# Attention pipeline: more steps of the next head started early, and the value products regrouped around the head boundary

A Trainium2 kernel in raw Bass, reviewed for correctness before it was run.

## The reference

~~~python
import numpy as np
import jax
import jax.numpy as jnp
def _softmax(x, axis=-1):
    return jax.nn.softmax(x, axis=axis)
def _gelu(x):
    return jax.nn.gelu(x, approximate=True)
def _silu(x):
    return jax.nn.silu(x)
def _sigmoid(x):
    return jax.nn.sigmoid(x)
def _layernorm(x, axis=-1, eps=1e-05):
    m = jnp.mean(x, axis=axis, keepdims=True)
    v = jnp.var(x, axis=axis, keepdims=True)
    return (x - m) / jnp.sqrt(v + eps)
def _scatter_add(tgt, idx, src, axis=0):
    return tgt.at[idx].add(src)
def _segment_sum(src, seg, n):
    return jax.ops.segment_sum(src, seg, n)
kernel_name = 'mk_decoder_postln_d1_seqx_r8_240588'
def setup_inputs(seed: int=0):
    np.random.seed(seed)
    _w = jnp.asarray
    def _rec_inputs():
        import jax
        import jax.numpy as jnp
        _rk = jax.random.key(seed)
        x = -0.000125 + 0.9999 * jax.random.normal(jax.random.fold_in(_rk, 1), (4, 256, 256), jnp.float32)
        _lenS = 256 - jax.random.randint(jax.random.fold_in(_rk, 7), (4,), 0, max(1, 256 // 4) + 1, jnp.int32)
        _lenS2 = 256 - jax.random.randint(jax.random.fold_in(_rk, 8), (4,), 0, max(1, 256 // 4) + 1, jnp.int32)
        itok_BxS_13_99985 = jax.random.randint(jax.random.fold_in(_rk, 11), (4, 256), 13, 99986, jnp.int32)
        _ctx_2048P = jax.random.normal(jax.random.fold_in(_rk, 12), (4, 16, 256), jnp.float32)
        _ctx_2048c = jax.random.dirichlet(jax.random.fold_in(_rk, 512), 0.3 * jnp.ones((16,), jnp.float32), (4, 256))
        _ctx_2048t = jnp.einsum('bsk,bkd->bsd', _ctx_2048c, _ctx_2048P)
        _ctx_2048t = _ctx_2048t * jax.lax.rsqrt(jnp.mean(jnp.square(_ctx_2048t)) + 1e-12) * 0.953939
        ctx_2048 = 6.82029e-06 + 0.0200006 * (_ctx_2048t + 0.3 * jax.random.normal(jax.random.fold_in(_rk, 612), (4, 256, 256), jnp.float32))
        return (x, itok_BxS_13_99985, ctx_2048)
    x, itok_BxS_13_99985, ctx_2048 = _rec_inputs()
    def _L0_attn_setup():
        import jax, jax.numpy as jnp
        import numpy as np
        HIDDEN = 256
        HEADS = 16
        HEAD_DIM = HIDDEN // HEADS
        SCALE = 1.0 / np.sqrt(HEAD_DIM).astype(np.float32)
        key = jax.random.key(seed)
        k1, k2, k3, k4, k5 = jax.random.split(key, 5)
        B, QL = (8, 128)
        NB, BS = (32, 128)
        query = jax.random.normal(k1, (B, QL, HIDDEN), dtype=jnp.float32)
        kv_k = jax.random.normal(k2, (NB, BS, HIDDEN), dtype=jnp.float32)
        kv_v = jax.random.normal(k3, (NB, BS, HIDDEN), dtype=jnp.float32)
        Wq = jax.random.normal(k4, (HIDDEN, HIDDEN), dtype=jnp.float32) * (1.0 / np.sqrt(HIDDEN))
        Wo = jax.random.normal(k5, (HIDDEN, HIDDEN), dtype=jnp.float32) * (1.0 / np.sqrt(HIDDEN))
        return {'query': query, 'kv_k': kv_k, 'kv_v': kv_v, 'Wq': Wq, 'Wo': Wo}
    _L0_attn_all = _L0_attn_setup()
    _L0_attn_in = {k: v for k, v in _L0_attn_all.items() if k in ('kv_k', 'kv_v', 'Wq', 'Wo')}
    del _L0_attn_all
    def _L0_xattn_setup():
        import jax, jax.numpy as jnp
        import numpy as np
        B, S, D = (4, 512, 256)
        E = 4
        F = 1024 // E
        VOCAB = 12500
        key = jax.random.key(seed)
        k1, k2, k3, k4, k5 = jax.random.split(key, 5)
        hidden_states = jax.random.normal(k1, (B, S, D), dtype=jnp.float32)
        token_ids = jax.random.randint(k2, (B, S), 0, VOCAB, dtype=jnp.int64)
        Wg = jax.random.normal(k3, (E, F, D), dtype=jnp.float32) * 0.02
        Wu = jax.random.normal(k4, (E, F, D), dtype=jnp.float32) * 0.02
        Wd = jax.random.normal(k5, (E, D, F), dtype=jnp.float32) * 0.02
        return {'hidden_states': hidden_states, 'token_ids': token_ids, 'Wg': Wg, 'Wu': Wu, 'Wd': Wd}
    _L0_xattn_all = _L0_xattn_setup()
    _L0_xattn_in = {k: v for k, v in _L0_xattn_all.items() if k in ()}
    del _L0_xattn_all
    def _L0_ffn_setup():
        import jax, jax.numpy as jnp
        import numpy as np
        HIDDEN = 256
        FFN = 176
        N_EXPERTS = 64
        TOP_K = 6
        N_SHARED = 2
        SHARED_FFN = FFN * N_SHARED
        ROUTED_SCALING = 1.0
        EPS = 1e-20
        def _moe_forward(x, gate_w, w_gate_up, w_down, ws_gate_up, ws_down):
            T = x.shape[0]
            logits = jnp.einsum('th,eh->te', x.astype(jnp.float32), gate_w.astype(jnp.float32))
            scores = jax.nn.softmax(logits, axis=-1)
            topk_w, topk_ids = jax.lax.top_k(scores, TOP_K)
            topk_w = topk_w / (jnp.sum(topk_w, axis=-1, keepdims=True) + EPS)
            topk_w = topk_w * ROUTED_SCALING
            comb = jnp.zeros((T, N_EXPERTS), dtype=x.dtype)
            comb = comb.at[jnp.arange(T)[:, None], topk_ids].add(topk_w.astype(x.dtype))
            gu = jnp.einsum('th,efh->tef', x, w_gate_up)
            g, u = (gu[..., :FFN], gu[..., FFN:])
            act = jax.nn.silu(g) * u
            act = act * comb[:, :, None]
            routed = jnp.einsum('tef,ehf->th', act, w_down)
            sgu = jnp.einsum('th,fh->tf', x, ws_gate_up)
            sg, su = (sgu[..., :SHARED_FFN], sgu[..., SHARED_FFN:])
            shared = jnp.einsum('tf,hf->th', jax.nn.silu(sg) * su, ws_down)
            return routed + shared
        key = jax.random.key(seed)
        k0, k1, k2, k3, k4, k5 = jax.random.split(key, 6)
        hidden_states = jax.random.normal(k0, (1, 32, HIDDEN), dtype=jnp.float32)
        gate_w = jax.random.normal(k1, (N_EXPERTS, HIDDEN), dtype=jnp.float32) * 0.05
        w_gate_up = jax.random.normal(k2, (N_EXPERTS, 2 * FFN, HIDDEN), dtype=jnp.float32) * 0.02
        w_down = jax.random.normal(k3, (N_EXPERTS, HIDDEN, FFN), dtype=jnp.float32) * 0.02
        ws_gate_up = jax.random.normal(k4, (2 * SHARED_FFN, HIDDEN), dtype=jnp.float32) * 0.02
        ws_down = jax.random.normal(k5, (HIDDEN, SHARED_FFN), dtype=jnp.float32) * 0.02
        return {'hidden_states': hidden_states, 'gate_w': gate_w, 'w_gate_up': w_gate_up, 'w_down': w_down, 'ws_gate_up': ws_gate_up, 'ws_down': ws_down}
    _L0_ffn_all = _L0_ffn_setup()
    _L0_ffn_in = {k: v for k, v in _L0_ffn_all.items() if k in ('gate_w', 'w_gate_up', 'w_down', 'ws_gate_up', 'ws_down')}
    del _L0_ffn_all
    return {'x': x, 'itok_BxS_13_99985': itok_BxS_13_99985, 'ctx_2048': ctx_2048, 'L0_attn_kv_k': _L0_attn_in['kv_k'], 'L0_attn_kv_v': _L0_attn_in['kv_v'], 'L0_attn_Wq': _L0_attn_in['Wq'], 'L0_attn_Wo': _L0_attn_in['Wo'], 'L0_ffn_gate_w': _L0_ffn_in['gate_w'], 'L0_ffn_w_gate_up': _L0_ffn_in['w_gate_up'], 'L0_ffn_w_down': _L0_ffn_in['w_down'], 'L0_ffn_ws_gate_up': _L0_ffn_in['ws_gate_up'], 'L0_ffn_ws_down': _L0_ffn_in['ws_down']}
def reference(x, itok_BxS_13_99985, ctx_2048, L0_attn_kv_k, L0_attn_kv_v, L0_attn_Wq, L0_attn_Wo, L0_ffn_gate_w, L0_ffn_w_gate_up, L0_ffn_w_down, L0_ffn_ws_gate_up, L0_ffn_ws_down):
    import jax
    import jax.numpy as jnp
    def _L0_attn_ref(query, kv_k, kv_v, Wq, Wo):
        import jax, jax.numpy as jnp
        import numpy as np
        HIDDEN = 256
        HEADS = 16
        HEAD_DIM = HIDDEN // HEADS
        SCALE = 1.0 / np.sqrt(HEAD_DIM).astype(np.float32)
        B, QL, _ = query.shape
        NB, BS, _ = kv_k.shape
        KV = NB * BS
        Q = (query @ Wq.T).reshape(B, QL, HEADS, HEAD_DIM)
        K = kv_k.reshape(KV, HEADS, HEAD_DIM)
        V = kv_v.reshape(KV, HEADS, HEAD_DIM)
        scores = jnp.einsum('bqhd,khd->bhqk', Q, K) * SCALE
        attn = jax.nn.softmax(scores, axis=-1)
        out = jnp.einsum('bhqk,khd->bqhd', attn, V).reshape(B, QL, HIDDEN)
        return out @ Wo.T
    def _L0_xattn_ref(hidden_states, token_ids, Wg, Wu, Wd):
        import jax, jax.numpy as jnp
        import numpy as np
        B, S, D = (4, 512, 256)
        E = 4
        F = 1024 // E
        VOCAB = 12500
        tokens_per_expert = VOCAB // E
        tid = jnp.clip(token_ids, 0, VOCAB - 1)
        expert_ids = jnp.minimum(tid // tokens_per_expert, E - 1)
        out = jnp.zeros_like(hidden_states)
        for e in range(E):
            g = jax.nn.silu(jnp.einsum('bsd,fd->bsf', hidden_states, Wg[e]))
            u = jnp.einsum('bsd,fd->bsf', hidden_states, Wu[e])
            y = jnp.einsum('bsf,df->bsd', g * u, Wd[e])
            out = jnp.where((expert_ids == e)[..., None], y, out)
        return out
    def _L0_ffn_ref(hidden_states, gate_w, w_gate_up, w_down, ws_gate_up, ws_down):
        import jax, jax.numpy as jnp
        import numpy as np
        HIDDEN = 256
        FFN = 176
        N_EXPERTS = 64
        TOP_K = 6
        N_SHARED = 2
        SHARED_FFN = FFN * N_SHARED
        ROUTED_SCALING = 1.0
        EPS = 1e-20
        def _moe_forward(x, gate_w, w_gate_up, w_down, ws_gate_up, ws_down):
            T = x.shape[0]
            logits = jnp.einsum('th,eh->te', x.astype(jnp.float32), gate_w.astype(jnp.float32))
            scores = jax.nn.softmax(logits, axis=-1)
            topk_w, topk_ids = jax.lax.top_k(scores, TOP_K)
            topk_w = topk_w / (jnp.sum(topk_w, axis=-1, keepdims=True) + EPS)
            topk_w = topk_w * ROUTED_SCALING
            comb = jnp.zeros((T, N_EXPERTS), dtype=x.dtype)
            comb = comb.at[jnp.arange(T)[:, None], topk_ids].add(topk_w.astype(x.dtype))
            gu = jnp.einsum('th,efh->tef', x, w_gate_up)
            g, u = (gu[..., :FFN], gu[..., FFN:])
            act = jax.nn.silu(g) * u
            act = act * comb[:, :, None]
            routed = jnp.einsum('tef,ehf->th', act, w_down)
            sgu = jnp.einsum('th,fh->tf', x, ws_gate_up)
            sg, su = (sgu[..., :SHARED_FFN], sgu[..., SHARED_FFN:])
            shared = jnp.einsum('tf,hf->th', jax.nn.silu(sg) * su, ws_down)
            return routed + shared
        B, S, H = hidden_states.shape
        x = hidden_states.reshape(-1, H)
        out = _moe_forward(x, gate_w, w_gate_up, w_down, ws_gate_up, ws_down)
        return out.reshape(B, S, H)
    x = _layernorm(x + _L0_attn_ref(x, L0_attn_kv_k, L0_attn_kv_v, L0_attn_Wq, L0_attn_Wo), axis=-1)
    x = _layernorm(x + _L0_xattn_ref(x, itok_BxS_13_99985, ctx_2048, ctx_2048, ctx_2048), axis=-1)
    x = _layernorm(x + _L0_ffn_ref(x, L0_ffn_gate_w, L0_ffn_w_gate_up, L0_ffn_w_down, L0_ffn_ws_gate_up, L0_ffn_ws_down), axis=-1)
    return x
_drawn_inputs = setup_inputs
def setup_inputs(seed=0):
    import zlib
    import numpy as np
    out = dict(_drawn_inputs(seed))
    spreads = {}
    factors = {'L0_ffn_gate_w': 8.0,
     'L0_ffn_w_gate_up': 8.0,
     'L0_ffn_w_down': 8.0,
     'L0_ffn_ws_gate_up': 2.846,
     'L0_ffn_ws_down': 2.839}
    for name, (base, spread) in spreads.items():
        noise = np.random.default_rng([zlib.crc32(name.encode()), seed]).standard_normal(out[name].shape)
        drawn = base * np.exp(spread * noise) if base else spread * noise
        out[name] = jnp.asarray(drawn.astype(out[name].dtype))
    for name, factor in factors.items():
        out[name] = (out[name] * factor).astype(out[name].dtype)
    return out
~~~

## The kernel before

This version passed the check below.

Parts that the change does not touch are left out, as marked.

~~~python
import numpy as np
import concourse.bass as bass
from concourse import mybir
from contextlib import ExitStack
F32 = mybir.dt.float32
BF16 = mybir.dt.bfloat16
I32 = mybir.dt.int32
U32 = mybir.dt.uint32
ALU = mybir.AluOpType
ACT = mybir.ActivationFunctionType
AX = mybir.AxisListType
P = 128
T, D = 1024, 256
DC = D // P
QT = T // P
HEADS, HD = 16, 16
KV = 4096
KT = KV // P
SCALE = 1.0 / 4.0
EPS = 1e-5
GROUPS = [(0, 0), (0, 1), (0, 2), (1, 0), (1, 1), (2, 0)]
RUNS = [(0, 3), (1, 2), (2, 1)]
ROWS = len(GROUPS) * HD
MROWS = 3
RING = 4
AHEAD = 3
HALF = 512
PAIRS = QT * KV // 1024
FIRST_PAIRS = 6
STEPS = 2 * KT
ROWS_AT = (STEPS - 4, STEPS - 1)
STARTED = 3
SLOTS = 4
SG = STEPS // 4
CHS = [1024, 512]
E1 = 4
F1 = 256
VOCAB = 12500
def attention(nc, ctx, a, oT, keep):
    sb = lambda name, shape, dt: ctx.enter_context(nc.sbuf_tensor(name, shape, dt))
    pb = lambda name, shape: ctx.enter_context(nc.psum_tensor(name, shape, F32))
    sem = lambda name: ctx.enter_context(nc.semaphore(name))
    flat = oT[:, :, :].rearrange("p h t -> p (h t)")
    taken = [0]
    def early(*shape):
        size = int(np.prod(shape))
        view = flat[:, taken[0]:taken[0] + size]
        taken[0] += size
        if len(shape) > 1:
            view = view.rearrange("p (a n) -> p a n", a=shape[0])
        return view
    def early_bf16(*shape):
        size = int(np.prod(shape))
        view = flat[:, taken[0]:taken[0] + size // 2].bitcast(BF16)
        taken[0] += size // 2
        names = {2: ("p (a n) -> p a n", {"a": shape[0]}),
                 3: ("p (a b n) -> p a b n", {"a": shape[0], "b": shape[1] if len(shape) > 2 else 1})}
        return view.rearrange(names[len(shape)][0], **names[len(shape)][1])
    xT = early(DC, T)
    wqT = early(DC, D)
    kstack = [sb(f"kstack{b}", [ROWS + MROWS, KV], BF16) for b in range(RING)]
    qstack = [sb(f"qstack{b}", [ROWS + MROWS, T], BF16) for b in range(RING)]
    ksrc = [[early(CHS[0]) for i in range(4)], [sb(f"ksrc{i}", [P, CHS[1]], F32) for i in range(2)]]
    kres = [[early(CHS[0]) for i in range(2)], [sb(f"kres{i}", [P, CHS[1]], F32) for i in range(2)]]
    kpart = [[early_bf16(3, CHS[0]) for i in range(3)], [sb(f"kpart{i}", [P, 3, CHS[1]], BF16) for i in range(2)]]
    qpart = early_bf16(4, 3, HALF)
    vstage = [sb(f"vstage{b}", [P, KT, HD], F32) for b in range(2)]
    vpad = [sb(f"vpad{b}", [P, KT, 32], F32) for b in range(2)]
    weights = sb("weights", [P, SLOTS, 4, HALF], F32)
    wflat = weights[:, :, :, :].rearrange("p a b n -> p (a b n)")
    keep = dict(keep, ids=wflat[:, 0:T].bitcast(I32), idf=wflat[:, T:2 * T],
                ge=wflat[:, 2 * T:5 * T].rearrange("p (e t) -> p e t", e=3))
    mx4 = sb("mx4", [P, QT, 4], F32)
    mres = sb("mres", [P, QT], F32)
    mres2 = sb("mres2", [P, QT], F32)
    m3 = sb("m3", [P, QT, 3], BF16)
    ident = sb("ident_bf", [P, P], BF16)
    zero = sb("zero", [P, KT * HD], F32)
    Mb = pb("Mb", [P, 2, 1024])
    Sb = pb("Sb", [P, 3, HALF])
    Ob = pb("Ob", [P, HALF])
    Qb = [Mb[:, 0, 0:HALF], Mb[:, 1, 0:HALF], Sb[:, 0, :], Sb[:, 1, :]]
    kparts = nc.dram_tensor("kparts", [3, D, KV], BF16, kind="Internal").ap()
    qparts = nc.dram_tensor("qparts", [3, D, T], BF16, kind="Internal").ap()
    s_x = sem("s_x")
    s_ksrc = [[sem(f"s_ksrc{c}{i}") for i in range(len(ksrc[c]))] for c in range(DC)]
    s_q = sem("s_q")
    s_hm = sem("s_hm")
    s_rl = sem("s_rl")
    s_kp = sem("s_kp")
    s_kpo = sem("s_kpo")
    s_qw = sem("s_qw")
    s_kw = [[sem(f"s_kw{c}{i}") for i in range((4, 2)[c])] for c in range(DC)]
    s_qfirst = sem("s_qfirst")
    s_first = [sem(f"s_first{i}") for i in range(4)]
    s_zero = sem("s_zero")
    s_const = sem("s_const")
    s_stack = [sem(f"s_stack{b}") for b in range(RING)]
    s_vload = [sem(f"s_vload{b}") for b in range(2)]
    s_v = sem("s_v")
    s_mx = sem("s_mx")
    s_mred = sem("s_mred")
    s_mch = sem("s_mch")
    s_mid = sem("s_mid")
    s_m3 = sem("s_m3")
    s_mt = sem("s_mt")
    s_qm = sem("s_qm")
    s_st = sem("s_st")
    s_exp = sem("s_exp")
    s_pv = sem("s_pv")
    s_ot = sem("s_ot")
    s_ids = sem("s_ids")
    block = ctx.enter_context(nc.Block())
    LOADED = 2 * len(RUNS) * 16
    NCHS = [KV // ch for ch in CHS]
    UNITS = [("k", 0), ("k", 1), ("q", 0), ("q", 1)] + [("k", i) for i in range(2, NCHS[0])] + [("q", 2), ("q", 3)]
    def unit(u):
        kind, i = UNITS[u]
        if kind == "q":
            return Qb[i], kres[0][u % 2][:, 0:HALF], [qpart[:, i, part, :] for part in range(3)]
        return ksrc[0][i], kres[0][u % 2], [kpart[0][i % 3][:, part, :] for part in range(3)]
    TURNS = [(0, 0)] + [turn for u in range(len(UNITS)) for turn in ((u + 1, 0), (u, 1)) if turn[0] < len(UNITS)]
    nth_turn = {turn: n + 1 for n, turn in enumerate(TURNS)}
    RING_OF = [(kind, k) for n in range(STEPS)
               for kind, k in [("row", half) for half in range(2) if ROWS_AT[half] == n] + [("block", n)]]
    def bank(kind, k):
        return RING_OF.index((kind, k)) % 3
    LAST_BANKS = [Sb[:, n, :] for n in range(3)] + [Mb[:, n // 2, n % 2 * HALF:(n % 2 + 1) * HALF] for n in range(4)]
    def block_bank(n, last):
        return LAST_BANKS[n % len(LAST_BANKS)] if last else Sb[:, bank("block", n), :]
    def bank_free(h, kind, k):
        at = RING_OF.index((kind, k)) - 3
        kind, k = RING_OF[at]
        before = at < 0
        if kind == "row":
            return s_qm, 2 * (h - before) + 3 + k
        return s_exp, STEPS * (h - before) + k + 1
    @block.sync
    def _(sp):
        def load_chunk(c, i):
            buffers = len(ksrc[c])
            if i >= buffers:
                sp.wait_ge(s_kp, i - buffers + 1)
            sp.dma_start(ksrc[c][i % buffers][:, :], a["kT"][:, c, i * CHS[c]:(i + 1) * CHS[c]]
                         ).then_inc(s_ksrc[c][i % buffers], 16)
        def store_chunk(c, i):
            if c == 0:
                sp.wait_ge(s_rl, nth_turn[UNITS.index(("k", i)), 1])
            else:
                sp.wait_ge(s_kp, i + 1)
            sp.dma_start(kparts[:, c * P:(c + 1) * P, i * CHS[c]:(i + 1) * CHS[c]].rearrange("a p n -> p a n"),
                         kpart[c][i % (3, 2)[c]][:, :, :]).then_inc(s_kw[c][i % (4, 2)[c]], 16)
        def store_q(n):
            sp.wait_ge(s_rl, nth_turn[UNITS.index(("q", n)), 1])
            c, half = n // 2, n % 2
            sp.dma_start(qparts[:, c * P:(c + 1) * P, half * HALF:(half + 1) * HALF].rearrange("a p n -> p a n"),
                         qpart[:, n, :, :]).then_inc(s_qw, 16)
        def first_stack(i):
            sp.wait_ge(s_kw[0][i], 16)
            keys, row = slice(i * CHS[0], (i + 1) * CHS[0]), 0
            for part, n in RUNS:
                sp.dma_start(kstack[0][row:row + n * HD, keys],
                             kparts[part:part + 1, 0:HD, keys].broadcast_to([n, HD, CHS[0]])).then_inc(s_first[i], 16)
                row += n * HD
        def load_stack(h, b):
            row = 0
            for part, n in RUNS:
                rows = slice(row, row + n * HD)
                sp.dma_start(kstack[b][rows, :],
                             kparts[part:part + 1, bass.ds(h * HD, HD), :].broadcast_to([n, HD, KV])
                             ).then_inc(s_stack[b], 16)
                sp.dma_start(qstack[b][rows, :],
                             qparts[0:n, bass.ds(h * HD, HD), :]).then_inc(s_stack[b], 16)
                row += n * HD
        def load_v(h, b):
            sp.dma_start(vstage[b][:, :, :], a["v"][bass.ds(h, 1), :, :].rearrange("o p n -> p (o n)")
                         .rearrange("p (k d) -> p k d", k=KT)).then_inc(s_vload[b], 16)
        sp.dma_start(wqT[:, :, :], a["wqT"]).then_inc(s_x, 16)
        load_chunk(0, 0)
        sp.dma_start(xT[:, :, :], a["xT"]).then_inc(s_x, 16)
        for i in range(1, NCHS[0]):
            load_chunk(0, i)
        sp.dma_start(keep["ids"][:, :], a["ids"].rearrange("(o t) -> o t", o=1).broadcast_to([P, T])).then_inc(s_ids, 16)
        load_v(0, 0)
        load_v(1, 1)
        store_chunk(0, 0)
        store_chunk(0, 1)
        store_q(0)
        store_q(1)
        first_stack(0)
        sp.wait_ge(s_qw, 2 * 16)
        row = 0
        for part, n in RUNS:
            sp.dma_start(qstack[0][row:row + n * HD, :], qparts[0:n, 0:HD, :]).then_inc(s_qfirst, 16)
            row += n * HD
        for i in range(1, NCHS[0]):
            if i + 1 < NCHS[0]:
                store_chunk(0, i + 1)
            first_stack(i)
        for h in range(1, AHEAD):
            load_stack(h, h)
        store_q(2)
        store_q(3)
        for i in range(2):
            load_chunk(1, i)
        for i in range(NCHS[1]):
            if i + 2 < NCHS[1]:
# ... lines 208 to 231 left out
    def _(pool):
# ... lines 233 to 258 left out
        def pad_v(h, b, nth, waits):
# ... lines 260 to 263 left out
            nc.gpsimd.tensor_tensor(vpad[b][:, :, 0:HD], vstage[b][:, :, :],
                                    zero[:, :].rearrange("p (k d) -> p k d", k=KT), ALU.add).then_inc(s_v, 1)
        pad_v(0, 0, 1, False)
        pool.wait_ge(s_v, 1)
# ... lines 268 to 291 left out
            pool.wait_ge(s_kp, i + 1)
        for h in range(2, RING):
            pad_v(h, h % 2, h // 2 + 1, True)
        with pool.Fori(1, HEADS // RING) as i:
            for b in range(RING):
                pad_v(RING * i + b, b % 2, 2 * i + b // 2 + 1, True)
    @block.scalar
    def _(act):
        for u, second in TURNS:
            (kind, i), (src, res, part) = UNITS[u], unit(u)
            if second:
                act.wait_ge(s_rl, nth_turn[u, 0])
                nc.scalar.activation(part[1], res[:, :], ACT.Copy).then_inc(s_hm, 1)
            else:
                if kind == "q":
                    act.wait_ge(s_q, i + 1)
                else:
                    act.wait_ge(s_ksrc[0][i], 16)
                    if i >= 3:
                        act.wait_ge(s_kw[0][i - 3], 16)
                nc.scalar.activation(part[0], src[:, :], ACT.Copy).then_inc(s_hm, 1)
        def move_rows(h, b, half):
            act.wait_ge(s_mt, 2 * h + half + 1)
            nc.scalar.activation(qstack[b][ROWS:ROWS + MROWS, half * HALF:(half + 1) * HALF],
                                 Sb[ROWS:ROWS + MROWS, bank("row", half), :], ACT.Copy).then_inc(s_qm, 1)
        def exps(h, first, end, last=False):
            for n in range(first, end):
                g = n // 4
                act.wait_ge(s_st, STEPS * h + n + 1)
                if n % 4 == 0:
                    act.wait_ge(s_pv, SLOTS + SG * h + g - (SLOTS - 1))
                nc.scalar.activation(weights[:, g % SLOTS, n % 4, :], block_bank(n, last), ACT.Exp, scale=SCALE
                                     ).then_inc(s_exp, 1)
        def move_sums(h, half):
            act.wait_ge(s_pv, SLOTS + SG * h + (half + 1) * SG // 2)
            nc.scalar.activation(oT[:, bass.ds(h, 1), half * HALF:(half + 1) * HALF].rearrange("p o n -> p (o n)"),
                                 Ob[:, :], ACT.Copy).then_inc(s_ot, 1)
        def head(h, b, last):
            exps(h, STARTED, KT + STARTED, last)
            move_sums(h, 0)
            exps(h, KT + STARTED, ROWS_AT[0], last)
            if not last:
                move_rows(h + 1, (b + 1) % RING, 0)
            exps(h, ROWS_AT[0], ROWS_AT[1], last)
            if not last:
                move_rows(h + 1, (b + 1) % RING, 1)
            exps(h, ROWS_AT[1], STEPS, last)
            if not last:
                exps(h + 1, 0, STARTED)
            move_sums(h, 1)
        for half in range(2):
            move_rows(0, 0, half)
        exps(0, 0, STARTED)
        with act.Fori(0, HEADS // RING - 1) as i:
            for b in range(RING):
                head(RING * i + b, b, False)
        for h in range(HEADS - RING, HEADS):
            head(h, h % RING, h == HEADS - 1)
    @block.vector
    def _(dve):
        nc.vector.memset(zero[:, :], 0.0).then_inc(s_zero, 1)
        for u, second in TURNS:
            src, res, part = unit(u)
            if second:
                dve.wait_ge(s_hm, nth_turn[u, 1])
                dve.wait_ge(s_rl, nth_turn[u, 0])
                nc.vector.tensor_tensor(part[2], res[:, :], part[1], ALU.subtract).then_inc(s_rl, 1)
            else:
                dve.wait_ge(s_hm, nth_turn[u, 0])
                if u >= 2:
                    dve.wait_ge(s_rl, nth_turn[u - 2, 1])
                nc.vector.tensor_tensor(res[:, :], src[:, :], part[0], ALU.subtract).then_inc(s_rl, 1)
        def link(ins, count):
            ins.then_inc(s_mch, 1)
            dve.wait_ge(s_mch, count)
        CHAIN = 3
        def high_part(h, first):
            if not first:
                dve.wait_ge(s_mt, 2 * h)
            dve.wait_ge(s_mred, PAIRS * (h + 1))
            link(nc.vector.tensor_reduce(mres[:, :], mx4[:, :, :], AX.X, ALU.max), CHAIN * h + 1)
            nc.vector.tensor_copy(m3[:, :, 0], mres[:, :]).then_inc(s_mch, 1)
        def middle_part(h):
            dve.wait_ge(s_mch, CHAIN * h + 2)
            link(nc.vector.tensor_tensor(mres2[:, :], mres[:, :], m3[:, :, 0], ALU.subtract), CHAIN * h + 3)
            nc.vector.tensor_copy(m3[:, :, 1], mres2[:, :]).then_inc(s_mid, 1)
        def low_part(h):
            dve.wait_ge(s_mid, h + 1)
            nc.vector.tensor_tensor(m3[:, :, 2], mres2[:, :], m3[:, :, 1], ALU.subtract).then_inc(s_m3, 1)
        def maxima(h, first, chain):
            for j in range(PAIRS):
                qt, kc = (j % QT, j // QT) if first else (j // 4, j % 4)
                dve.wait_ge(s_mx, PAIRS * h + j + 1)
                nc.vector.tensor_reduce(mx4[:, qt, kc:kc + 1], Mb[:, j % 2, :], AX.X, ALU.max).then_inc(s_mred, 1)
                if chain and j == 0:
                    middle_part(h - 1)
                if chain and j == 1:
                    low_part(h - 1)
            high_part(h, first)
        maxima(0, True, False)
        middle_part(0)
        low_part(0)
        maxima(1, False, False)
        with dve.Fori(0, HEADS // RING - 1) as i:
            for b in range(RING):
                maxima(RING * i + b + 2, False, True)
        for h in range(HEADS - RING + 2, HEADS):
            maxima(h, False, True)
        middle_part(HEADS - 1)
        low_part(HEADS - 1)
    @block.tensor
    def _(pe):
        pe.wait_ge(s_x, 32)
        for n in range(4):
            c, half = n // 2, n % 2
            for k in range(DC):
                last = nc.tensor.matmul(Qb[n], wqT[:, k, c * P:(c + 1) * P],
                                        xT[:, k, half * HALF:(half + 1) * HALF], start=(k == 0), stop=(k == DC - 1))
            last.then_inc(s_q, 1)
        def pair(h, b, j, u, first):
            if u == 0 and not (first and j < 2):
                pe.wait_ge(s_mred, PAIRS * h + j - 1)
            qt, kc = (j % QT, j // QT) if first else (j // 4, j % 4)
            if first and u == 0 and qt == 0:
                pe.wait_ge(s_first[kc], len(RUNS) * 16)
            k0 = kc * 1024 + u * HALF
            last = nc.tensor.matmul(Mb[:, j % 2, u * HALF:(u + 1) * HALF], qstack[b][0:ROWS, qt * P:(qt + 1) * P],
                                    kstack[b][0:ROWS, k0:k0 + HALF], start=True, stop=True)
            if u == 1:
                last.then_inc(s_mx, 1)
        def max_rows(h, half):
            for qt in range(4):
                last = nc.tensor.matmul(Sb[ROWS:ROWS + MROWS, bank("row", half), qt * P:(qt + 1) * P], m3[:, 4 * half + qt, :],
                                        ident[:, :], start=True, stop=True)
            last.then_inc(s_mt, 1)
        def weigh(h, b, g):
            half, s = g // (SG // 2), g % (SG // 2)
            if s == 0:
                if g == 0:
                    pe.wait_ge(s_v, h + 1)
                pe.wait_ge(s_ot, 2 * h + half + 1)
            pe.wait_ge(s_exp, STEPS * h + 4 * g + 4)
            for c in range(4):
                last = nc.tensor.matmul(Ob[32 * c:32 * c + 32, :], vpad[b % 2][:, 4 * s + c, :],
                                        weights[:, g % SLOTS, c, :], start=(s == 0), stop=(s == SG // 2 - 1),
                                        skip_group_check=True)
            last.then_inc(s_pv, 1)
        def steps(h, b, nth, left, first, end):
            for n in range(first, end):
                half, kt = n // KT, n % KT
                if n in ROWS_AT and left >= 1:
                    if n == ROWS_AT[0]:
                        pe.wait_ge(s_m3, h + 2)
                    part = ROWS_AT.index(n)
                    pe.wait_ge(*bank_free(h, "row", part))
                    max_rows(h + 1, part)
                if n % KT == 0:
                    pe.wait_ge(s_qm, 2 * h + half + 1)
                if left < 1 and n >= 3:
                    if n >= len(LAST_BANKS):
                        pe.wait_ge(s_exp, STEPS * h + n - len(LAST_BANKS) + 1)
                elif not (isinstance(h, int) and h == 0 and n < 3):
                    pe.wait_ge(*bank_free(h, "block", n))
                elif n == 1:
                    pe.wait_ge(s_qm, 2)
                nc.tensor.matmul(block_bank(n, left < 1), kstack[b][:, kt * P:(kt + 1) * P],
                                 qstack[b][:, half * HALF:(half + 1) * HALF], start=True, stop=True
                                 ).then_inc(s_st, 1)
                j = n // 2 + FIRST_PAIRS
                if j < PAIRS and left >= 1:
                    pair(h + 1, (b + 1) % RING, j, n % 2, False)
                elif left >= 2:
                    if j == PAIRS and n % 2 == 0:
                        stacked(b + 2, nth)
                    pair(h + 2, (b + 2) % RING, j - PAIRS, n % 2, False)
                if left >= 1 and n >= 5 and n % 4 == 1:
                    weigh(h, b, n // 4 - 1)
                if left < 1 and n >= 8 and n % 4 == 0:
                    weigh(h, b, n // 4 - 2)
        def stacked(b, nth):
            pe.wait_ge(s_stack[b % RING], LOADED * (nth + b // RING - (b % RING == 0)))
        def head(h, b, nth, left):
            steps(h, b, nth, left, STARTED, STEPS)
            if left >= 1:
                b1, nth1 = (b + 1) % RING, nth + (b + 1) // RING
                steps(h + 1, b1, nth1, left - 1, 0, STARTED - 1)
                weigh(h, b, SG - 1)
                steps(h + 1, b1, nth1, left - 1, STARTED - 1, STARTED)
            else:
                weigh(h, b, SG - 2)
                weigh(h, b, SG - 1)
        pe.wait_ge(s_qfirst, len(RUNS) * 16)
        for j in range(PAIRS):
            for u in range(2):
                pair(0, 0, j, u, True)
        pe.wait_ge(s_rl, len(TURNS))
        pe.wait_ge(s_const, 1)
        pe.wait_ge(s_m3, 1)
        for half in range(2):
            max_rows(0, half)
        stacked(1, 1)
        for j in range(FIRST_PAIRS):
            for u in range(2):
                pair(1, 1, j, u, False)
        pe.sem_inc(s_pv, SLOTS)
        pe.sem_inc(s_ot, 1)
        steps(0, 0, 1, 2, 0, STARTED)
        with pe.Fori(0, HEADS // RING - 1) as i:
            for b in range(RING):
                head(RING * i + b, b, i + 1, 2)
        for h in range(HEADS - RING, HEADS):
            head(h, h % RING, h // RING + 1, min(2, HEADS - 1 - h))
def project_and_experts(nc, ctx, oT, keep):
    sb = lambda name, shape, dt: ctx.enter_context(nc.sbuf_tensor(name, shape, dt))
    sem = lambda name: ctx.enter_context(nc.semaphore(name))
    banks = [ctx.enter_context(nc.psum_tensor(f"bank{i}", [P, 2, HALF], F32)) for i in range(4)]
    x, woT, ctxT, mask, ident = (keep[n] for n in ("x", "woT", "ctxT", "mask", "ident"))
    den = sb("den", [P, 4, P], F32)
    rden = sb("rden", [P, P], F32)
    rres = sb("rres", [P, P], F32)
    rpart = sb("rpart", [P, 3, P], BF16)
    rrow = sb("rrow", [3 * HEADS, T], BF16)
    att = sb("att", [P, DC, T], F32)
    stats = sb("stats", [P, QT, 6], F32)
    mv = sb("mv", [P, QT, 2], F32)
    var = sb("var", [P, QT], F32)
    std = sb("std", [P, QT], F32)
    rstd = sb("rstd", [P, QT], F32)
    x1 = sb("x1", [P, QT, D], F32)
    x1T = sb("x1T", [P, DC, T], F32)
    silu = sb("silu", [P, 2, HALF], F32)
    hid = oT[:, 0:E1 * 2, :].rearrange("p (e f) t -> p e f t", f=2)
    xm = oT[:, E1 * 2:E1 * 4, :].rearrange("p (e c) t -> p e c t", c=DC)
    s_den = sem("s_den")
    s_rden = sem("s_rden")
    s_rrow = sem("s_rrow")
    s_u = sem("s_u")
    s_uc = sem("s_uc")
    s_r = sem("s_r")
    s_dch = sem("s_dch")
    s_att = sem("s_att")
    s_proj = sem("s_proj")
    s_sum = sem("s_sum")
    s_var = sem("s_var")
    s_std = sem("s_std")
    s_x1 = sem("s_x1")
    s_tr = sem("s_tr")
    s_x1T = sem("s_x1T")
    s_xm = [sem("s_xmd"), sem("s_xmp")]
    s_z = sem("s_z")
    s_si = sem("s_si")
    s_h = sem("s_h")
    s_y = sem("s_y")
    s_x2 = sem("s_x2")
    block = ctx.enter_context(nc.Block())
    SPREAD = T // P
    def order_of_z():
        for e in range(E1):
            for half in range(2):
                for f in range(2):
                    yield e, half, f
    @block.sync
    def _(sp):
        for g in range(4):
            sp.dma_start(den[:, g, :], oT[32 * g + HD:32 * g + HD + 1, :, :]).then_inc(s_den, 16)
        sp.wait_ge(s_rden, 1)
        for part in range(3):
            sp.dma_start(rrow[part * HEADS:(part + 1) * HEADS, :].rearrange("h (c t) -> h c t", c=SPREAD),
                         rpart[:, part, :]).then_inc(s_rrow, 16)
    @block.gpsimd
    def _(pool):
        for qt in range(QT):
            pool.wait_ge(s_x1T, qt + 1)
            t = slice(qt * P, (qt + 1) * P)
            for e in (2, 3):
                m = mask[:, e, t].rearrange("p (o t) -> p o t", o=1).broadcast_to([P, DC, P])
                nc.gpsimd.tensor_tensor(xm[:, e, :, t], x1T[:, :, t], m, ALU.mult).then_inc(s_xm[1], 1)
                pool.wait_ge(s_xm[1], 2 * qt + e - 1)
    @block.scalar
    def _(act):
        for c in range(DC):
            act.wait_ge(s_u, c + 1)
            nc.scalar.activation(att[:, c, :], banks[c][:, :, :].rearrange("p a n -> p (a n)"), ACT.Copy
                                 ).then_inc(s_uc, 1)
        def root(nth):
            act.wait_ge(s_var, nth)
            nc.scalar.activation(std[:, :], var[:, :], ACT.Sqrt).then_inc(s_std, 1)
        root(1)
        for qt in range(QT):
            act.wait_ge(s_tr, qt + 1)
            nc.scalar.activation(x1T[:, :, qt * P:(qt + 1) * P], banks[2 + qt % 2][:, 0, 0:D]
                                 .rearrange("p (c n) -> p c n", c=DC), ACT.Copy).then_inc(s_x1T, 1)
        for n in range(4 * E1):
            act.wait_ge(s_z, n + 1)
            if n >= 2:
                act.wait_ge(s_h, n - 1)
            nc.scalar.activation(silu[:, n % 2, :], banks[n % 4][:, 0, :], ACT.Silu).then_inc(s_si, 1)
        root(2)
    @block.vector
    def _(dve):
        order = [0]
        def link(ins):
            order[0] += 1
            ins.then_inc(s_dch, 1)
            dve.wait_ge(s_dch, order[0])
        dve.wait_ge(s_den, 64)
        link(nc.vector.tensor_tensor(den[:, 0:2, :], den[:, 0:2, :], den[:, 2:4, :], ALU.add))
        link(nc.vector.tensor_tensor(den[:, 0, :], den[:, 0, :], den[:, 1, :], ALU.add))
        link(nc.vector.reciprocal(rden[:, :], den[:, 0, :]))
        link(nc.vector.tensor_copy(rpart[:, 0, :], rden[:, :]))
        link(nc.vector.tensor_tensor(rres[:, :], rden[:, :], rpart[:, 0, :], ALU.subtract))
        link(nc.vector.tensor_copy(rpart[:, 1, :], rres[:, :]))
        nc.vector.tensor_tensor(rpart[:, 2, :], rres[:, :], rpart[:, 1, :], ALU.subtract).then_inc(s_rden, 1)
        dve.wait_ge(s_uc, DC)
        for n in range(2 * DC):
            half, c = n // DC, n % DC
            t = slice(half * HALF, (half + 1) * HALF)
            dve.wait_ge(s_r, n + 1)
            nc.vector.tensor_tensor(att[:, c, t], banks[2 + c][:, half, :], att[:, c, t], ALU.mult
                                    ).then_inc(s_att, 1)
        def statistics(nth, qt, bank, base):
            nc.vector.tensor_tensor(base, bank, base, ALU.add).then_inc(s_sum, 1)
            dve.wait_ge(s_sum, nth)
            link(nc.vector.bn_stats(stats[:, qt, :], base))
            link(nc.vector.bn_aggr(mv[:, qt, :], stats[:, qt, :]))
        def deviations(nth):
            nc.vector.tensor_scalar(var[:, :], mv[:, :, 1], EPS, None, ALU.add).then_inc(s_var, 1)
            dve.wait_ge(s_std, nth)
            link(nc.vector.reciprocal(rstd[:, :], std[:, :]))
        def normalise(qt, out, base, done):
            nc.vector.tensor_scalar(out, base, mv[:, qt, 0:1], rstd[:, qt:qt + 1], ALU.subtract,
                                    ALU.mult).then_inc(done, 1)
        for qt in range(QT):
            dve.wait_ge(s_proj, qt + 1)
            statistics(qt + 1, qt, banks[qt % 2][:, 0, 0:D], x[:, qt, :])
        deviations(1)
        for qt in range(QT):
            normalise(qt, x1[:, qt, :], x[:, qt, :], s_x1)
        for qt in range(QT):
            dve.wait_ge(s_x1T, qt + 1)
            t = slice(qt * P, (qt + 1) * P)
            for e in (0, 1):
                m = mask[:, e, t].rearrange("p (o t) -> p o t", o=1).broadcast_to([P, DC, P])
                nc.vector.tensor_tensor(xm[:, e, :, t], x1T[:, :, t], m, ALU.mult).then_inc(s_xm[0], 1)
        for n, (e, half, f) in enumerate(order_of_z()):
            dve.wait_ge(s_si, n + 1)
            nc.vector.tensor_tensor(hid[:, e, f, half * HALF:(half + 1) * HALF], banks[n % 4][:, 0, :],
                                    silu[:, n % 2, :], ALU.mult).then_inc(s_h, 1)
        dve.wait_ge(s_x1, QT)
        for qt in range(QT):
            dve.wait_ge(s_y, qt + 1)
            statistics(QT + qt + 1, qt, banks[qt % 2][:, 0, 0:D], x1[:, qt, :])
        deviations(2)
        for qt in range(QT):
            normalise(qt, x[:, qt, :], x1[:, qt, :], s_x2)
    @block.tensor
    def _(pe):
        for c in range(DC):
            for half in range(2):
                for j in range(2):
                    for q in range(4):
                        last = nc.tensor.matmul(banks[c][32 * q:32 * q + 32, half, :], keep["pick"][:, j, :],
                                                oT[:, 8 * c + 2 * q + j, half * HALF:(half + 1) * HALF],
# ... lines 655 to 689 left out
        for qt in range(QT):
            if qt >= 2:
                pe.wait_ge(s_sum, QT + qt - 1)
            for e in range(E1):
                for f in range(2):
                    last = nc.tensor.matmul(banks[qt % 2][:, 0, 0:D], hid[:, e, f, qt * P:(qt + 1) * P],
                                            ctxT[:, e, f, :], start=(e == 0 and f == 0), stop=(e == E1 - 1 and f == 1))
            last.then_inc(s_y, 1)
NE, FFN, TOPK = 64, 176, 6
FC = FFN // 2
SF = 2 * FFN
SFC = SF // FC
UNROLL = 4
TILES = -(-((T * TOPK + NE * (P - 1)) // P) // UNROLL) * UNROLL
ALL = TILES + UNROLL
PICKS = QT * TOPK
ROW = D + NE
FP16 = mybir.dt.float16
def mixture(nc, ctx, a, keep, out):
    sb = lambda name, shape, dt: ctx.enter_context(nc.sbuf_tensor(name, shape, dt))
    pb = lambda name, shape: ctx.enter_context(nc.psum_tensor(name, shape, F32))
    sem = lambda name: ctx.enter_context(nc.semaphore(name))
# ... lines 712 to 777 left out
    A = [pb(f"A{b}", [P, HALF]) for b in range(2)]
    G = [pb(f"G{b}", [P, HALF]) for b in range(2)]
    H = [pb(f"H{b}", [P, HALF]) for b in range(2)]
    Y = [pb(f"Y{b}", [P, HALF]) for b in range(2)]
    count_row, count_col, end_col = A[1][:, 0:NE], A[1][0:NE, NE:NE + 1], A[1][0:NE, NE + 1:NE + 2]
    owner_all, found_at = A[1][:, P:P + ALL], A[1][:, 2 * P:2 * P + ALL]
    SHARED = [(G[0], G[1]), (H[1], A[0])]
    rows = nc.dram_tensor("rows", [T, ROW], F32, kind="Internal").ap()
    sums = [nc.dram_tensor(f"sums{b}", [T + P, D], F32, kind="Internal").ap() for b in range(2)]
# ... lines 787 to 841 left out
    ROUNDS = TILES // UNROLL
    LEAST = T * TOPK // P // UNROLL
    HT = QT // 2
    SPAN = 4
    assert (ROUNDS - LEAST) % SPAN == 0
    def steps(engine, step):
        engine.wait_ge(s_row, 2)
        used = engine.value_load(rounds[0:1, 1:2], min_val=LEAST, max_val=ROUNDS)
# ... lines 850 to 866 left out
    def after(engine, s, value, n, first):
        if not (isinstance(n, int) and n < first):
            engine.wait_ge(s, value)
    @block.sync
    def _(sp):
# ... lines 872 to 887 left out
        def step(n, r):
            sp.wait_ge(s_dn, n + 1)
            sp.sem_inc(s_all, 1)
            load_weights(n + UNROLL, r)
        used = steps(sp, step)
        for r in range(UNROLL):
            sp.wait_ge(s_w[r], 32 * (used + 1))
# ... lines 895 to 910 left out
    def _(pool):
# ... lines 912 to 947 left out
        def step(n, r):
# ... lines 949 to 957 left out
            nc.gpsimd.indirect_dma_start(sums[r % 2], bass.IndirectOffsetOnAxis(ap=dst[r][:, :], axis=0), yt[r][:, :], None,
                                         compute_op=ALU.add).then_inc(s_add[r % 2], 16)
        steps(pool, step)
        for b in range(2):
            pool.wait_ge(s_back[b], 32)
# ... lines 963 to 966 left out
    def _(act):
# ... lines 968 to 1013 left out
        def step(n, r):
# ... lines 1015 to 1018 left out
            put_target(n, r)
        steps(act, step)
        for b in range(2):
            h = slice(b * HT, (b + 1) * HT)
# ... lines 1023 to 1030 left out
    def _(dve):
# ... lines 1032 to 1109 left out
        def step(n, r):
# ... lines 1111 to 1124 left out
            nc.vector.tensor_scalar(yt[r][:, :], Y[b][:, 0:D], wcol[b][:, 0:1], None, ALU.mult).then_inc(s_yc, 1)
        steps(dve, step)
        def sums_of(b):
            dve.wait_ge(s_back[b], 32)
# ... lines 1129 to 1154 left out
    def _(pe):
# ... lines 1156 to 1205 left out
        SOUGHT = {4: (0, 1), 5: (1, 3), 6: (3, TOPK)}
# ... lines 1207 to 1241 left out
        def step(n, r):
# ... lines 1243 to 1256 left out
            last.then_inc(s_dn, 1)
        steps(pe, step)
def program(nc, a, out):
    with ExitStack() as whole:
        def kept(name, shape, dt=F32):
            t = whole.enter_context(nc.sbuf_tensor(name, shape, dt))
            return t[tuple(slice(None) for _ in shape)]
        keep = {
# ... lines 1265 to 1279 left out
            "s_ld": whole.enter_context(nc.semaphore("s_ld")),
        }
        with nc.sbuf_tensor("oT", [P, HEADS, T], F32) as oT:
# ... lines 1283 to 1288 left out
def kernel(x, itok_BxS_13_99985, ctx_2048, L0_attn_kv_k, L0_attn_kv_v, L0_attn_Wq, L0_attn_Wo, L0_ffn_gate_w,
# ... lines 1290 to 1294 left out
    arrays = {
# ... lines 1296 to 1299 left out
        "kT": chunks(np.asarray(L0_attn_kv_k).reshape(KV, D).T),
        "v": np.ascontiguousarray(np.asarray(L0_attn_kv_v).reshape(KT, P, HEADS, HD).transpose(2, 1, 0, 3)
                                  .reshape(HEADS, P, KT * HD)),
        "ids": np.ascontiguousarray(np.asarray(itok_BxS_13_99985).reshape(T)),
        "ctxT": np.ascontiguousarray(np.asarray(ctx_2048).transpose(0, 2, 1).reshape(E1, DC, P, F1)
# ... lines 1305 to 1314 left out
    a = {n: nc.dram_tensor(n + "_in", v.shape, mybir.dt.from_np(v.dtype), kind="ExternalInput").ap()
         for n, v in arrays.items()}
    out = nc.dram_tensor("out", (P, QT, D), F32, kind="ExternalOutput").ap()
# ... lines 1318 to 1321 left out
~~~

## The change

The change lets the scalar engine take five exponentials of the next head, instead of three, before it moves the finished head's sums out of PSUM, so it waits less on the last value product at a head boundary. The first value product of each half, which must follow that move, goes from step 5 of the half to step 7. The last product of a head keeps its place after the next head's second step, and the remaining early steps follow it.

~~~diff
--- before.py
+++ after.py
@@ -28,9 +28,9 @@
 PAIRS = QT * KV // 1024
 FIRST_PAIRS = 6
 STEPS = 2 * KT
 ROWS_AT = (STEPS - 4, STEPS - 1)
-STARTED = 3
+STARTED = 5
 SLOTS = 4
 SG = STEPS // 4
 CHS = [1024, 512]
 E1 = 4
@@ -463,9 +463,9 @@
                 elif left >= 2:
                     if j == PAIRS and n % 2 == 0:
                         stacked(b + 2, nth)
                     pair(h + 2, (b + 2) % RING, j - PAIRS, n % 2, False)
-                if left >= 1 and n >= 5 and n % 4 == 1:
+                if left >= 1 and n >= 5 and (n % KT == 7 or n % 4 == 1 and n % KT != 5):
                     weigh(h, b, n // 4 - 1)
                 if left < 1 and n >= 8 and n % 4 == 0:
                     weigh(h, b, n // 4 - 2)
         def stacked(b, nth):
@@ -473,11 +473,11 @@
         def head(h, b, nth, left):
             steps(h, b, nth, left, STARTED, STEPS)
             if left >= 1:
                 b1, nth1 = (b + 1) % RING, nth + (b + 1) // RING
-                steps(h + 1, b1, nth1, left - 1, 0, STARTED - 1)
+                steps(h + 1, b1, nth1, left - 1, 0, 2)
                 weigh(h, b, SG - 1)
-                steps(h + 1, b1, nth1, left - 1, STARTED - 1, STARTED)
+                steps(h + 1, b1, nth1, left - 1, 2, STARTED)
             else:
                 weigh(h, b, SG - 2)
                 weigh(h, b, SG - 1)
         pe.wait_ge(s_qfirst, len(RUNS) * 16)
~~~

## The check

The check is the build for the chip, then a run in the instruction-level simulator with its race detector on. The run must end, and the outputs must be finite and agree with the reference within bounds. The ways it can end:

A. it passes
B. a data race: two accesses to the same memory (SBUF, PSUM or DRAM) that nothing orders, a PSUM bank conflict among them
C. a semaphore race: a wait that different increments can meet, or an increment or clear that is not ordered with a wait and can change what the wait sees
D. deadlock or hang: instructions wait on each other for ever, whether the build finds the cycle, the simulator stops, or the run times out
E. NaN or inf turns up in an output or on the way
F. wrong values: finite, but they differ from the reference by more than the check allows
G. a read of memory that was never written or still holds another tile's data, or an access out of bounds
H. the build refuses the kernel: no space, an operand or instruction that the hardware rules do not allow, or a check of the builder such as low-precision accumulation
I. the chip stops the program with an error

## The review, before the run

**Order on the tensor engine.** For `left >= 1`, the new condition fires at n = 7, 9, 13, …, 29, 33, 39, 41, …, 61. With `n // 4 - 1` these give groups 0 to 14 once each. Group 15 follows in `head`, after steps 0 and 1 of the next head, as before. The last head keeps its own rule, n = 8, 12, …, 60, plus groups 14 and 15. All 16 groups per head are issued in order.

**Deadlock at the boundary.** The scalar engine now runs exp(h,63), exp(h+1,0..4), then `move_sums(h, 1)`.
- exp(h+1,4) waits for `s_pv` ≥ 16(h+1)+2, which is group 13 of head h, issued at n = 57.
- Step 3 waits for exp 0, and step 4 for exp 1.
- Steps 5, 6 and 7 wait for exps 2, 3 and 4. Group 0 at n = 7 then waits for `s_ot`.
- `move_sums(h, 1)` needs group 15, which needs only exp(h,63).

Nothing here is circular.

**Deadlock in mid-head.** `move_sums(h, 0)` now follows exp 36 and needs group 7, issued at n = 33. Group 8 at n = 39 needs that move, and steps 37 to 39 need exps 34 to 36. In the last head, group 7 is at n = 36 and group 8 at n = 40, which also works.

**`weights` slots and `Ob`.** The slot rule `s_pv` ≥ 16h+g+1 still means the group four earlier is done. `Ob` is read only after its half's groups, and overwritten only after `s_ot`. Both are safe.

**Start-up.** exps(0,0,5) needs `s_pv` ≥ 2 at n = 4, and `pe.sem_inc(s_pv, SLOTS)` supplies 4. Steps 3 and 4 take `bank_free`, which asks for exps 0 and 1. This is safe. The aliases of `weights` (`ids`, `idf`, `ge`) are written by exps in the same order as before; the pool code that uses them is not shown.

**PSUM banks of the last head.** This place deserves the least trust. The tensor engine chooses with `block_bank(n, left < 1)`. Head 14 has `left` = 1, so its early steps of head 15 run with `left` = 0 and use `LAST_BANKS`. Blocks 0 to 2 go to `Sb` banks 0 to 2, block 3 to `Mb[:, 0, 0:512]` and block 4 to `Mb[:, 0, 512:1024]`.

The scalar engine's early exps are `exps(h + 1, 0, STARTED)`. They do not pass `last`, so the default `last=False` holds. Its `block_bank(n, False)` gives `Sb` bank n % 3.

With three early steps the two maps agreed, since n = 0, 1, 2 name the same banks in both. With five they part:
- exp(15,3) reads `Sb[:, 0, :]` while block 3 lies in `Mb`.
- exp(15,4) reads `Sb[:, 1, :]` while block 4 lies in `Mb`.

**What orders those reads.** The tensor engine writes `Sb[:, 0, :]` again at n = 7, after `s_exp` ≥ 64·15 + 7 − 7 + 1 = 961, which is exp(15,0) only. The stray read by exp(15,3) is the one that raises `s_exp` to 964, and it waits only for `s_st` ≥ 964, which is step 3. Step 7's write and that read are therefore unordered both ways.

The same holds for n = 8. It waits for 962 and writes `Sb[:, 1, :]`, while exp(15,4) is number 965. The first wait that covers exp 3 is in group 0, and it comes after step 8's matmul. Steps 3 to 6 wait for nothing.

The Trainium skill's PSUM page says hardware does not arbitrate two engines on one bank and quadrant, so a semaphore must separate them. None does here.

**Values.** The exps for key blocks 3 and 4, first 512 queries of head 15, come from block 0 or 7 and block 1 or 8. The numbers are finite but belong to the wrong keys. The effect is diluted: 256 of 4096 keys, one head of sixteen. The race report should come before any comparison.

**Other checks.** `Mb` is free for the last head, because `max_rows(15)` waited for `s_m3` ≥ 16, after all maxima. Shapes, dtypes and space are unchanged. The stray reads touch written PSUM, so neither NaN nor an unwritten read follows.

Chances: A 4%, B 84%, C 1%, D 2%, E 1%, F 6%, G 1%, H 0.5%, I 0.5%.

Forecast: B.

## The result

The version failed with a data race.

~~~text
PsumBankConflict: PSUM bank conflict (core 0): Activation READ(Sb) and the earlier PE WRITE(Sb) both use PSUM bank 4, partitions 0-31, and nothing orders them: the earlier instruction is PE instruction #3088 and engine Activation is only synchronized with PE instructions through #3084. Two engines may not access one 2048-byte PSUM bank within the same 32-partition quadrant at the same time, reads included and whether or not their bytes overlap (here partitions 0-127 on PE and 0-127 on Activation): the bank is one single-ported RAM per partition and the hardware does not arbitrate. On trn2 the NEFF runs to completion and NRT reports TRAINIUM_NC_ERROR_TYPE_PSUM_COLLISION (NRT_EXEC_COMPLETED_WITH_ERR, code 1004), a colliding read can return corrupted data and a colliding Activation or DVE write is mostly dropped; measured for every pairing of a PE write, an Activation read or write and a DVE read or write in one block, clean across quadrants and across banks. Order the two with a semaphore wait, or put them on different banks. (neuron-cc's scheduler fences such pairs, in a pass concourse does not run; Tile serializes the accesses to each PSUM bank.)
Prior Instruction I-6830 :  PE Matmult wait:S[s_exp]>=961 out=[dt.float32@Sb_set:[[1536, 128], [1, 512]]] in=[dt.bfloat16@qstack3_set:[[1024, 99], [1, 512]], dt.bfloat16@kstack3_set+896:[[4096, 99], [1, 128]]] start_tensor_calc=True stop_tensor_calc=True tile_size=(128, 128) tile_position=(0, 0)  update:S[s_st]++1
Current Instruction I-2480 : ACT Activation wait:S[s_st]>=964 out=[dt.float32@weights_set+1536:[[8192, 128], [1, 512]]] in=[dt.float32@Sb_set:[[1536, 128], [1, 512]], 0, 0.25, 0] func=ActivationFunctionType.Exp  update:S[s_exp]++1
~~~

## The repair

A later version passed the same check. Against the failing version:

~~~diff
--- before.py
+++ after.py
@@ -331,19 +331,19 @@
             move_sums(h, 0)
             exps(h, KT + STARTED, ROWS_AT[0], last)
             if not last:
                 move_rows(h + 1, (b + 1) % RING, 0)
             exps(h, ROWS_AT[0], ROWS_AT[1], last)
             if not last:
                 move_rows(h + 1, (b + 1) % RING, 1)
             exps(h, ROWS_AT[1], STEPS, last)
             if not last:
-                exps(h + 1, 0, STARTED)
+                exps(h + 1, 0, STARTED, isinstance(h, int) and h == HEADS - 2)
             move_sums(h, 1)
         for half in range(2):
             move_rows(0, 0, half)
         exps(0, 0, STARTED)
         with act.Fori(0, HEADS // RING - 1) as i:
             for b in range(RING):
                 head(RING * i + b, b, False)
         for h in range(HEADS - RING, HEADS):
             head(h, h % RING, h == HEADS - 1)
~~~

## Why

**The fault.** The two engines choose the PSUM bank of a score block separately. For blocks 3 and 4 of the last head, this version makes them choose different banks.

The tensor engine writes to `block_bank(n, left < 1)`. For h = 14 the last loop passes `min(2, HEADS - 1 - h)` = 1 as `left`. `head` then calls `steps(h + 1, b1, nth1, left - 1, ...)`, so head 15's early steps run with `left` = 0 and use `LAST_BANKS`. Blocks 0 to 2 go to the three `Sb` banks. Block 3 goes to `Mb[:, 0, 0:512]` and block 4 to `Mb[:, 0, 512:1024]`.

The scalar engine takes head 15's early exponentials in head 14, with `exps(h + 1, 0, STARTED)`. That call leaves `last=False`, so `block_bank(n, False)` gives `Sb[:, n % 3, :]` here. With `STARTED = 3` the two maps name the same banks for n = 0, 1, 2, so the missing argument did no harm. With `STARTED = 5`, exp(15,3) reads `Sb[:, 0, :]` and exp(15,4) reads `Sb[:, 1, :]`, where those blocks were never placed.

**How the message arises.**
- The current instruction waits for `S[s_st]>=964`. Since 64·15 + 3 + 1 = 964, it is exp(15,3). Its output `weights_set+1536` is slot 0, column group 3, which fits. Its input is `Sb` at offset 0.
- The prior instruction waits for `S[s_exp]>=961` and takes `kstack3_set+896`. Since 7·128 = 896 and 64·15 + 7 − 7 + 1 = 961, it is step 7 of head 15. `LAST_BANKS[7 % 7]` is `Sb[:, 0, :]`.
- Waiting for 961 covers, of head 15, exp(15,0) only. exp(15,3) is the one that raises `s_exp` to 964.
- In the other direction, exp(15,3) waits only for step 3. Steps 3 to 7 issue one matmul each and nothing else. That agrees with the message's PE numbers 3084 and 3088, four apart.

Neither side waits for the other, so the checker reports the bank. `Mb` fills banks 0 to 3, so `Sb[:, 0, :]` is bank 4.

**The repair.** One line changes: `exps(h + 1, 0, STARTED, isinstance(h, int) and h == HEADS - 2)`. At h = 14 the scalar engine now uses the same map as the tensor engine. Inside the `Fori` the flag is false. That is right, because the loop covers heads 0 to 11 only.

exp(15,3) then reads `Mb[:, 0, 0:512]`. That bank is next written at step 10, which waits for `s_exp` ≥ 960 + 10 − 7 + 1 = 964, exactly exp(15,3). Step 11 waits for 965 in the same way.

This is a cure. The reader now takes the block it was meant to take, and the existing waits protect that bank. A semaphore wait between step 7 and exp(15,3) would only have removed this report. Before step 7 `Sb[:, 0, :]` holds block 0, after it block 7, and never head 15's block 3 (not run).

The new `weigh` condition and the split of the early steps at 2 have nothing to do with the fault. The repair leaves both as they were, and the check passes.

**Not settled.** The run stopped at the first report. exp(15,4) against step 8 on `Sb[:, 1, :]` is the same fault by the same arithmetic, but it was not reported. How far the output would have been off was not run.

## On a chip

Yes. The Trainium skill's PSUM page says the hardware does not arbitrate such a pair: if the two overlap in time, the run ends with status 1004 and the read can return wrong data. Even without an overlap, the code has exp(15,3) and exp(15,4) read other key blocks' scores, so part of head 15 would be wrong (not run).

## The review in hindsight

The review was right in letter and in cause. The step that decided it was comparing the two callers of `block_bank` for head 15 with actual values. The tensor engine reaches it with `left` = 0, while the scalar engine's early call does "not pass `last`, so the default `last=False` holds". It then tabulated both maps and saw that they agree for n = 0, 1, 2 and part at 3.

It also predicted the pair the tool named: step 7 waiting for 961 against exp(15,3) waiting for `s_st` ≥ 964, on `Sb[:, 0, :]`.

It ranked the race ahead of wrong values because the race report should precede any comparison, and the run ended that way. No real flaw shows.

## What to carry to other kernels

When a constant sets how far one engine runs ahead, list for every early trip the buffer that the producer and the consumer each compute, especially where the last iteration uses a different map. A default argument can be harmless only because two maps agree on the first few indices. If the two sides name different banks, repair the address and check the waits that guard it: a wait alone would order the accesses but still read the wrong block.
